# A change to a kernel

A Trainium2 kernel in raw Bass. Each change is traced through the code before it is run; then its result is given, and at the end why.

## The kernel

This version passes the check below. Parts that the changes do not touch are left out, as marked.

~~~python
from contextlib import ExitStack
import numpy as np
import concourse.bass as bass
from concourse import mybir
F32 = mybir.dt.float32
I32 = mybir.dt.int32
U32 = mybir.dt.uint32
ALU = mybir.AluOpType
ACT = mybir.ActivationFunctionType
AX_X = mybir.AxisListType.X
P = 128
EPS = 1e-5
FLT_MAX = float(np.finfo(np.float32).max)
NAN_TO_NUM_INF = 1e4
def gnn_moe_program(nc, x, src, dst, ew, conv, gate_w, gate_b, w1, b1, w2, b2, out):
    N, D = x.shape
    (E,) = src.shape
    NE, _, F = w1.shape
    H = D // P
    TILES = -(-N // P)
    TAIL = N - (TILES - 1) * P
    NPAD = TILES * P
# ... lines 23 to 37 stand in the diff
    ST = ESLOT // P
    ROW = 2 * D + 2
    FAR = 1 << 20
    assert CAP <= ESLOT
    XG = [(0, 6), (6, 12), (12, 18), (18, TILES)]
    h_dram = [nc.dram_tensor(f"h{l}", (N, D), F32, kind="Internal").ap() for l in range(2)]
    ebuf = nc.dram_tensor("expert_rows", (NE * ESLOT, ROW), F32, kind="Internal").ap()
    with ExitStack() as ctx:
        def sb(name, shape, dt=F32):
            return ctx.enter_context(nc.sbuf_tensor(name, shape, dt))
        def sem(name):
# ... lines 49 to 55 stand in the diff
        edges = aggT[:, :, :].rearrange("p h n -> p (h n)")
        GE = GROUPS * P
# ... lines 58 to 82 stand in the diff
        we1 = sb("we1", [P, 2, H, F])
        we2 = sb("we2", [P, 2, FT, D])
        be2 = sb("be2", [1, 2, D])
        st = sb("st", [P, TILES, 6])
        mv = sb("mv", [P, TILES, 2])
        sd = sb("sd", [P, TILES])
        sq = sb("sq", [P, TILES])
        rs = sb("rs", [P, TILES])
        bst = sb("bst", [P, H, NB, 6])
# ... lines 92 to 100 left out
        rank_i = sb("rank_i", [P, NE], I32)
        rank = sb("rank", [P, NE])
        base_i = sb("base_i", [P, NE], I32)
        base = sb("base", [P, NE])
# ... lines 105 to 108 left out
        tok_i = sb("tok_i", [P, TILES], I32)
        tok_f = sb("tok_f", [P, TILES])
# ... lines 111 to 113 left out
        inT = [b[:, FT * ESLOT:(FT + H) * ESLOT].rearrange("p (h s) -> p h s", h=H) for b in (xf, zf)]
        erow = [af[:, i * ST * ROW:(i + 1) * ST * ROW].rearrange("p (s r) -> p s r", s=ST) for i in range(2)]
        yv = af[:, 2 * ST * ROW:2 * ST * ROW + D]
# ... lines 117 to 123 stand in the diff
        meta_in = sem("meta_in")
        small_in = sem("small_in")
        consts = sem("consts")
        pads = sem("pads")
        tail_zero = sem("tail_zero")
        fill_ready = sem("fill_ready")
        filled = sem("filled")
        dve_chain = sem("dve_chain")
        meta_f = sem("meta_f")
        meta_rel = sem("meta_rel")
        pe_meta = sem("pe_meta")
        metaE_done = sem("metaE_done")
        var_ready = sem("var_ready")
        sqrt_done = sem("sqrt_done")
        rows_norm = sem("rows_norm")
        pe_tr = sem("pe_tr")
        tr_out = sem("tr_out")
        pe_h = sem("pe_h")
        h_out = sem("h_out")
        h_stored = sem("h_stored")
        staged = sem("staged")
        pool_go = sem("pool_go")
# ... lines 146 to 151 stand in the diff
        bvar_ready = sem("bvar_ready")
        bsqrt_done = sem("bsqrt_done")
        coef_ready = sem("coef_ready")
        y_out = sem("y_out")
        act_in = sem("act_in")
# ... lines 157 to 170 left out
        in_out = sem("in_out")
# ... lines 172 to 179 left out
        B2, G, B, BNG, BNB = range(5)
        VEC = NE * FT
        def vec(l, which, h=None):
            c = VEC + (l * 5 + which) * H
            return cols[:, c:c + H] if h is None else cols[:, c + h:c + h + 1]
# ... lines 185 to 191 stand in the diff
            xt = x[0:(TILES - 1) * P, :].rearrange("(t p) d -> p t d", p=P)
            for g, (a, b) in enumerate(XG):
                if b == TILES:
                    sp.wait_ge(tail_zero, 1)
                    sp.dma_start(rows[0:TAIL, TILES - 1, D:2 * D], x[(TILES - 1) * P:, :]).then_inc(x_in[g], 16)
                    b -= 1
                sp.dma_start(rows[:, a:b, D:2 * D], xt[:, a:b, :]).then_inc(x_in[g], 16)
            whole, rest = CHUNKS - 1 - (GROUPS - 1) * P, E - (CHUNKS - 1) * P
            sp.wait_ge(meta_zero, 4)
            for ap, to in ((src, metaI[:, 0]), (dst, metaI[:, 1]), (ew, metaF[:, 2])):
                g3, cut = (GROUPS - 1) * P * P, (CHUNKS - 1) * P
# ... lines 203 to 221 stand in the diff
                sp.dma_start(be2[:, e % 2, :], b2[e:e + 1, :]).then_inc(w_in[e % 2], 16)
            for l in range(2):
                ht = h_dram[l][0:(TILES - 1) * P, :].rearrange("(t p) d -> p t d", p=P)
                for a, b in XG:
                    sp.wait_ge(h_out, l * NP + -(-b // 2))
                    if b == TILES:
                        b -= 1
# ... lines 229 to 234 stand in the diff
            for a, b in XG:
                sp.wait_ge(x1_ready, -(-b // 2))
                if b == TILES:
                    b -= 1
                    sp.dma_start(out[b * P:, :], rows[0:TAIL, b, D:2 * D]).then_inc(x1_stored, 16)
                sp.dma_start(ot[:, a:b, :], rows[:, a:b, D:2 * D]).then_inc(x1_stored, 16)
            sp.wait_ge(dispatched, 16 * TILES)
            for e in range(NE):
                if e >= 2:
                    sp.wait_ge(y_ready, ST * (e - 1))
# ... lines 245 to 252 left out
        def _(pool):
# ... lines 254 to 260 left out
            nc.gpsimd.iota(base_i[:, :], [[ESLOT, NE]], base=0, channel_multiplier=0).then_inc(consts, 1)
            nc.gpsimd.iota(tok_i[:, :], [[P, TILES]], base=0, channel_multiplier=1).then_inc(consts, 1)
            nc.gpsimd.memset(ident[:, :], 0.0).then_inc(consts, 1)
            nc.gpsimd.memset(upper[:, :], 1.0).then_inc(consts, 1)
            nc.gpsimd.memset(ones[:, :], 1.0).then_inc(consts, 1)
            pool.wait_ge(consts, 8)
            nc.gpsimd.affine_select(out=ident[:, :], in_=ident[:, :], compare_op=ALU.not_equal, fill=1.0, base=0,
                                    pattern=[[-1, P]], channel_multiplier=1).then_inc(consts, 1)
            nc.gpsimd.affine_select(out=upper[:, :], in_=upper[:, :], compare_op=ALU.is_ge, fill=0.0, base=0,
                                    pattern=[[1, P]], channel_multiplier=-1).then_inc(consts, 1)
# ... lines 271 to 279 stand in the diff
                    for b in range(2):
                        pool.wait_ge(staged, i * 2 + (l * (BLOCKS + 1) + b + 1))
                        pool.sem_inc(pool_go, 1)
                        for k in range(BLOCK):
                            nc.gpsimd.indirect_dma_start(
# ... lines 285 to 290 stand in the diff
                    out=ebuf, out_offset=bass.IndirectOffsetOnAxis(ap=slot_i[:, t:t + 1], axis=0),
                    in_=rows[:, t, :], in_offset=None, bounds_check=NE * ESLOT - 1, oob_is_err=False,
                ).then_inc(dispatched, 16)
            pool.wait_ge(x1_stored, 16 * 5)
            for i in range(NE * ST):
                e, s = divmod(i, ST)
                pool.wait_ge(y_ready, i + 1)
                nc.gpsimd.indirect_dma_start(
                    out=out, out_offset=bass.IndirectOffsetOnAxis(ap=erow[e % 2][:, s, 2 * D:2 * D + 1].bitcast(I32), axis=0),
                    in_=yo[:, i % 4, :], in_offset=None, bounds_check=N - 1, oob_is_err=False,
                ).then_inc(y_sent[i % 4], 16)
# ... lines 302 to 317 stand in the diff
                    a = relT[:, g, :] if k == 1 else metaF[:, k, g, :]
# ... lines 319 to 372 stand in the diff
                pe.wait_ge(act_in, (NB + need) * H)
                if j >= 2:
                    pe.wait_ge(x1_ready, j - 1)
                for k in range(w):
                    for h in range(H):
# ... lines 378 to 385 stand in the diff
                    for h in range(H):
                        nc.tensor.matmul(o, aggT[:, h, (t + k) * P:(t + k + 1) * P], gw[:, h, :], start=(h == 0), stop=False)
                    mm = nc.tensor.matmul(o, ones[0:1, :], gb[:, :], start=False, stop=True)
            mm.then_inc(pe_gate, 1)
            pe.wait_ge(hot_ready, 1)
# ... lines 391 to 404 stand in the diff
                    n = e * FT + f
                    if n >= 3:
                        pe.wait_ge(hid_out, n - 2)
                    for h in range(H):
# ... lines 409 to 414 stand in the diff
                    if n >= 3:
                        pe.wait_ge(y_read, n - 2)
                    o = bank[5 + n % 3][:, 0:D]
                    for f in range(FT):
                        nc.tensor.matmul(o, hid[e % 2][:, f, s * P:(s + 1) * P], we2[:, e % 2, f, :], start=(f == 0), stop=False)
# ... lines 420 to 464 stand in the diff
                    act.wait_ge(coef_ready, 2 * l + k + 1)
                    for n in range(NB * H):
                        j, fo = divmod(n, H)
                        a = zT[:, fo, 512 * j:512 * j + WIDTH[j]]
                        if k == 0:
                            nc.scalar.activation(a, a, ACT.Relu, bias=bof[:, fo:fo + 1], scale=bsc[:, fo:fo + 1]).then_inc(y_out, 1)
                        elif l == 0:
                            nc.scalar.activation(a, a, ACT.Relu, bias=bof[:, fo:fo + 1], scale=bsc[:, fo:fo + 1]).then_inc(act_in, 1)
# ... lines 473 to 480 stand in the diff
                act.wait_ge(pe_in, e + 1)
                if e >= 2:
                    act.wait_ge(pe_y, ST * (e - 1))
                for h in range(H):
                    c = nc.scalar.copy(inT[e % 2][:, h, :], bank[h][:, :])
                c.then_inc(in_out, 1)
                for f in range(FT):
                    n = e * FT + f
                    act.wait_ge(pe_hid, n + 1)
                    nc.scalar.activation(hid[e % 2][:, f, 0:CAP], bank[2 + n % 3][:, 0:CAP], ACT.Relu,
                                         bias=expert_bias(e, f)).then_inc(hid_out, 1)
        @block.vector
        def _(dve):
            chain = [0]
            def then(ins):
# ... lines 496 to 585 stand in the diff
                    then(c)
                    nc.vector.tensor_scalar(bsd[:, :], bmv[:, :, 1], EPS, None, ALU.add).then_inc(bvar_ready, 1)
# ... lines 588 to 591 left out
                    nc.vector.tensor_tensor(bof[:, :], vec(l, (B, BNB)[k]), bms[:, :], ALU.subtract).then_inc(coef_ready, 1)
            dve.wait_ge(coef_ready, 4)
            for n in range(NB * H):
                j, fo = divmod(n, H)
# ... lines 596 to 608 left out
            def each(a):
                return a[:, :].rearrange("p (o e) -> p o e", o=1).broadcast_to([P, TILES, NE])
# ... lines 611 to 659 left out
    conv = []
# ... lines 661 to 681 left out
~~~

## The check

Each version is built for the chip and then run in the instruction-level simulator with its race detector on. The run must end, and the outputs must be finite and agree with the reference within bounds. A version can fail by a data race, a semaphore race, a deadlock, NaN or inf, wrong values, a read of memory that it has not written, or a refusal by the build. The simulator fills memory that was never written with NaN and refuses most reads of bytes that still belong to an earlier tile.

## Change 1, to the kernel above

~~~diff
--- before.py
+++ after.py
@@ -23,15 +23,17 @@
     CHUNKS = -(-E // P)
     GROUPS = -(-CHUNKS // P)
     CROSS = TILES - 1
-    SLOTS = CHUNKS + CROSS
-    BLOCK = 10
-    GROUP = 5
+    BLOCK = 8
+    GROUP = 4
     BODY = 2 * BLOCK
-    ITER = SLOTS // BODY
-    BLOCKS = SLOTS // BLOCK
-    NGROUP = SLOTS // GROUP
-    assert SLOTS % BODY == 0 and H == 2
+    ITER = CHUNKS // BODY
+    BLOCKS = CHUNKS // BLOCK
+    NGROUP = CHUNKS // GROUP
+    XGROUP = CROSS // GROUP
+    assert CHUNKS % BODY == 0 and CROSS % GROUP == 0 and H == 2
     NB = -(-N // 512)
+    EARLY = [-(-(CHUNKS * 512 * (j + 1) // N + 10) // BODY) for j in range(NB)]
+    EARLY = [i for i in EARLY if i <= ITER - 3]
     FT = F // P
     CAP = max(1, -(-5 * N // (4 * NE)))
     ESLOT = 512
@@ -49,7 +51,7 @@
             return ctx.enter_context(nc.semaphore(name))
         rows = sb("rows", [P, TILES, ROW])
         xnT = sb("xnT", [P, H, NPAD])
-        aggT = sb("aggT", [P, H, NPAD])
+        aggT = sb("aggT", [P, H, NPAD + P])
         zT = sb("zT", [P, H, NPAD])
         msgs = sb("msgs", [P, BODY, D])
         S = sb("S", [P, 2 * GROUP, P])
@@ -58,25 +60,31 @@
         metaI = edges[:, 0:2 * GE].bitcast(I32).rearrange("p (k g e) -> p k g e", k=2, e=P)
         metaF = edges[:, 2 * GE:5 * GE].rearrange("p (k g e) -> p k g e", k=3, e=P)
         relT = edges[:, 5 * GE:6 * GE].rearrange("p (g e) -> p g e", e=P)
-        metaE = sb("metaE", [P, 3, SLOTS + BLOCK])
+        metaE = sb("metaE", [P, 3, CHUNKS + BLOCK])
+        metaX = sb("metaX", [P, 3, CROSS])
+        idx_x = sb("idx_x", [P, CROSS], I32)
         idx_now = sb("idx_now", [P, 2, BLOCK], I32)
         relw_now = sb("relw_now", [P, 2, 2, BLOCK])
-        offs = sb("offs", [1, SLOTS], I32)
+        offs_f = sb("offs_f", [1, CHUNKS])
+        offs = sb("offs", [1, CHUNKS], I32)
+        late_f = sb("late_f", [1, NB + 1])
+        late_i = sb("late_i", [1, 1], I32)
         iota_i = sb("iota_i", [P, P], I32)
         iota_f = sb("iota_f", [P, P])
         bound_i = sb("bound_i", [P, CROSS], I32)
         bound = sb("bound", [P, CROSS])
-        le_first, gt_first, pick = (
+        gt_first, pick = (
             edges[:, 6 * GE + P + k * GROUPS * CROSS:6 * GE + P + (k + 1) * GROUPS * CROSS].rearrange("p (g u) -> p g u", g=GROUPS)
-            for k in range(3))
-        t0 = sb("t0", [P, GROUPS])
-        t0n = sb("t0n", [P, GROUPS])
+            for k in range(2))
+        nfar = sb("nfar", [P, GROUPS])
         ident = sb("ident", [P, P])
         upper = sb("upper", [P, P])
         ones = sb("ones", [P, P])
         wc = sb("wc", [P, 2, 2, H, D])
         b1row = sb("b1row", [1, 2, D])
         colsrc = edges[:, 6 * GE:6 * GE + P]
+        farW = edges[:, 7 * GE:8 * GE].rearrange("p (g e) -> p g e", e=P)
+        far = edges[:, 8 * GE:9 * GE].rearrange("p (g e) -> p g e", e=P)
         cols = sb("cols", [P, P])
         gw = sb("gw", [P, H, NE])
         gb = sb("gb", [1, NE])
@@ -117,7 +125,7 @@
         ymask = af[:, 2 * ST * ROW + D:2 * ST * ROW + 2 * D]
         ya = af[:, 2 * ST * ROW + 2 * D:2 * ST * ROW + 3 * D]
         yo = msgs[:, 0:4, :]
-        fill = msgs[:, 0:3, :].rearrange("p c d -> p (c d)")[:, 0:ROW]
+        fill = zT[:, 0, 0:ROW]
         bank = [ctx.enter_context(nc.psum_tensor(f"bank{i}", [P, 512], F32)) for i in range(8)]
         x_in = [sem(f"x_in{g}") for g in range(len(XG))]
         meta_zero = sem("meta_zero")
@@ -146,6 +154,14 @@
         got = [sem(f"got{j}") for j in range(BODY)]
         s_ready = sem("s_ready")
         p_ready = sem("p_ready")
+        late_ready = sem("late_ready")
+        pe_far = sem("pe_far")
+        x_got = sem("x_got")
+        x_s = sem("x_s")
+        x_p = sem("x_p")
+        x_acc = sem("x_acc")
+        x_z = sem("x_z")
+        x_zout = sem("x_zout")
         acc_done = sem("acc_done")
         pe_z = sem("pe_z")
         z_out = sem("z_out")
@@ -185,7 +201,7 @@
         PAIRS = [(2 * j, min(2, TILES - 2 * j)) for j in range(-(-TILES // 2))]
         NP = len(PAIRS)
         WIDTH = [min(512, N - 512 * j) for j in range(NB)]
-        ACC = GROUP + SLOTS
+        ACC = GROUP + CHUNKS
         block = ctx.enter_context(nc.Block())
         @block.sync
         def _(sp):
@@ -203,19 +219,6 @@
                 sp.dma_start(to[:, 0:GROUPS - 1, :], ap[0:g3].rearrange("(g c e) -> c g e", c=P, e=P)).then_inc(meta_in, 16)
                 sp.dma_start(to[0:whole, GROUPS - 1, :], ap[g3:cut].rearrange("(c e) -> c e", e=P)).then_inc(meta_in, 16)
                 sp.dma_start(to[whole:whole + 1, GROUPS - 1, 0:rest], ap[cut:E].rearrange("(c e) -> c e", c=1)).then_inc(meta_in, 16)
-            for l in range(2):
-                for k in range(2):
-                    sp.dma_start(wc[:, l, k], conv[l]["w1" if k == 0 else "w2"].rearrange("(h p) n -> p h n", p=P)).then_inc(small_in, 16)
-                sp.dma_start(b1row[:, l, :], conv[l]["b1"].rearrange("(a n) -> a n", a=1)).then_inc(small_in, 16)
-                for k, name in enumerate(("b2", "g", "b", "bng", "bnb")):
-                    r = VEC + (l * 5 + k) * H
-                    sp.dma_start(colsrc[r:r + H, :], conv[l][name].rearrange("(h p) -> h p", p=P)).then_inc(small_in, 16)
-            sp.dma_start(colsrc[0:NE * FT, :], b1.rearrange("e (f p) -> (e f) p", p=P)).then_inc(small_in, 16)
-            sp.dma_start(gw[:, :, :], gate_w.rearrange("(h p) n -> p h n", p=P)).then_inc(small_in, 16)
-            sp.dma_start(gb[:, :], gate_b.rearrange("(a n) -> a n", a=1)).then_inc(small_in, 16)
-            sp.wait_ge(fill_ready, 2)
-            for i in range(NE * ST):
-                sp.dma_start(ebuf[i * P:(i + 1) * P, :], fill).then_inc(filled, 16)
             def load_expert(e):
                 sp.dma_start(we1[:, e % 2], w1[e].rearrange("(h p) f -> p h f", p=P)).then_inc(w_in[e % 2], 16)
                 sp.dma_start(we2[:, e % 2], w2[e].rearrange("(f p) n -> p f n", p=P)).then_inc(w_in[e % 2], 16)
@@ -229,6 +232,9 @@
                         sp.dma_start(h_dram[l][b * P:, :], rows[0:TAIL, b, 0:D]).then_inc(h_stored, 16)
                     sp.dma_start(ht[:, a:b, :], rows[:, a:b, 0:D]).then_inc(h_stored, 16)
                 if l == 0:
+                    sp.wait_ge(fill_ready, 2)
+                    for i in range(NE * ST):
+                        sp.dma_start(ebuf[i * P:(i + 1) * P, :], fill).then_inc(filled, 16)
                     load_expert(0)
                     load_expert(1)
             ot = out[0:(TILES - 1) * P, :].rearrange("(t p) d -> p t d", p=P)
@@ -271,9 +277,9 @@
             nc.gpsimd.memset(fill, 0.0).then_inc(fill_ready, 1)
             pool.wait_ge(fill_ready, 1)
             nc.gpsimd.memset(fill[:, 2 * D:2 * D + 1].bitcast(I32), FAR).then_inc(fill_ready, 1)
-            nc.gpsimd.memset(metaE[:, :, SLOTS:], 0.0).then_inc(pads, 1)
+            nc.gpsimd.memset(metaE[:, :, CHUNKS:], 0.0).then_inc(pads, 1)
             nc.gpsimd.memset(zT[:, :, N:], 0.0).then_inc(pads, 1)
-            pool.wait_ge(filled, 16 * NE * ST)
+            late = None
             for l in range(2):
                 pool.wait_ge(h_stored, 16 * 5 * (l + 1))
                 with pool.Fori(0, ITER, 1) as i:
@@ -285,6 +291,21 @@
                                 out=msgs[:, b * BLOCK + k, :], out_offset=None, in_=h_dram[l],
                                 in_offset=bass.IndirectOffsetOnAxis(ap=idx_now[:, b, k:k + 1], axis=0),
                             ).then_inc(got[b * BLOCK + k], 16)
+                if late is None:
+                    pool.wait_ge(late_ready, 1)
+                    late = pool.value_load(late_i[0:1, 0:1], min_val=0, max_val=E + NB)
+                with pool.If(late > 0):
+                    pool.wait_ge(acc_done, (l + 1) * ACC)
+                    for u in range(CROSS):
+                        if u >= BODY and u % GROUP == 0:
+                            pool.wait_ge(x_acc, l * CROSS + u - BODY + GROUP)
+                        nc.gpsimd.indirect_dma_start(
+                            out=msgs[:, u % BODY, :], out_offset=None, in_=h_dram[l],
+                            in_offset=bass.IndirectOffsetOnAxis(ap=idx_x[:, u:u + 1], axis=0),
+                        ).then_inc(x_got, 16)
+                        if u % GROUP == GROUP - 1:
+                            pool.wait_ge(x_got, 16 * (l * CROSS + u + 1))
+            pool.wait_ge(filled, 16 * NE * ST)
             pool.wait_ge(slots_ready, 1)
             for t in range(TILES):
                 nc.gpsimd.indirect_dma_start(
@@ -302,16 +323,35 @@
         @block.tensor
         def _(pe):
             pe.wait_ge(consts, 10)
-            def rows_to_T(n, col0):
-                for j, (t, w) in enumerate(PAIRS):
-                    pe.wait_ge(rows_norm, n * TILES + t + w)
-                    if j >= 2:
-                        pe.wait_ge(tr_out, n * NP + j - 1)
+            def rows_to_T(n, j):
+                t, w = PAIRS[j]
+                pe.wait_ge(rows_norm, n * TILES + t + w)
+                if j >= 2:
+                    pe.wait_ge(tr_out, n * NP + j - 1)
+                for h in range(H):
+                    for k in range(w):
+                        mm = nc.tensor.transpose(bank[6 + j % 2][:, h * 256 + k * P:h * 256 + (k + 1) * P],
+                                                 rows[:, t + k, h * P:(h + 1) * P], ident[:, :])
+                mm.then_inc(pe_tr, 1)
+            def h_rows(l, j):
+                t, w = PAIRS[j]
+                if l == 0:
+                    pe.wait_ge(tr_out, j + 1)
+                else:
+                    pe.wait_ge(act_in, min(NB, -(-(t + w) * P // 512)) * H)
+                if j >= 2:
+                    pe.wait_ge(h_out, l * NP + j - 1)
+                for k in range(w):
+                    o = bank[4 + j % 2][:, k * D:(k + 1) * D]
                     for h in range(H):
-                        for k in range(w):
-                            mm = nc.tensor.transpose(bank[col0 + j % 2][:, h * 256 + k * P:h * 256 + (k + 1) * P],
-                                                     rows[:, t + k, h * P:(h + 1) * P], ident[:, :])
-                    mm.then_inc(pe_tr, 1)
+                        nc.tensor.matmul(o, (xnT, zT)[l][:, h, (t + k) * P:(t + k + 1) * P], wc[:, l, 0, h, :], start=(h == 0), stop=False)
+                    mm = nc.tensor.matmul(o, ones[0:1, :], b1row[:, l, :], start=False, stop=True)
+                mm.then_inc(pe_h, 1)
+            def z_block(j, fo, b):
+                for h in range(H):
+                    mm = nc.tensor.matmul(bank[b][:, 0:WIDTH[j]], wc[:, l, 1, h, fo * P:(fo + 1) * P],
+                                          aggT[:, h, 512 * j:512 * j + WIDTH[j]], start=(h == 0), stop=(h == H - 1))
+                return mm
             pe.wait_ge(meta_rel, 1)
             for k in range(3):
                 for g in range(GROUPS):
@@ -319,54 +359,74 @@
                     mm = nc.tensor.transpose(bank[k][:, g * P:(g + 1) * P], a, ident[:, :])
             for k in range(3):
                 for g in range(GROUPS):
-                    mm = nc.tensor.matmul(bank[3][:, k * 32:k * 32 + CROSS], metaF[:, k, g, :], pick[:, g, :],
+                    a = farW[:, g, :] if k == 2 else metaF[:, k, g, :]
+                    mm = nc.tensor.matmul(bank[3][:, k * 32:k * 32 + CROSS], a, pick[:, g, :],
                                           start=(g == 0), stop=(g == GROUPS - 1))
             for g in range(GROUPS):
-                mm = nc.tensor.matmul(bank[4][0:1, g * P:(g + 1) * P], t0n[:, g:g + 1], ident[:, :], start=True, stop=True)
+                nc.tensor.matmul(bank[3][0:1, 96:97], nfar[:, g:g + 1], ones[:, 0:1], start=(g == 0), stop=(g == GROUPS - 1))
+            for g in range(GROUPS):
+                nc.tensor.matmul(bank[4][0:1, g * P:(g + 1) * P], metaF[:, 1, g, 0:1], ident[:, :], start=True, stop=True)
             pe.wait_ge(small_in, 16 * 19)
-            mm = nc.tensor.transpose(bank[5][:, 0:P], colsrc, ident[:, :])
-            mm.then_inc(pe_meta, 1)
-            rows_to_T(0, 6)
+            nc.tensor.transpose(bank[5][:, 0:P], colsrc, ident[:, :]).then_inc(pe_meta, 1)
+            for j in range(NP + 2):
+                if j < NP:
+                    rows_to_T(0, j)
+                if j == 2:
+                    pe.wait_ge(metaE_done, 5)
+                if j >= 2:
+                    h_rows(0, j - 2)
+            late = None
             for l in range(2):
-                srcT = xnT if l == 0 else zT
-                for j, (t, w) in enumerate(PAIRS):
-                    if l == 0:
-                        pe.wait_ge(tr_out, j + 1)
-                    else:
-                        pe.wait_ge(act_in, min(NB, (t + w) * P // 512 + 1 if ((t + w) * P) % 512 else (t + w) * P // 512) * H)
-                    if j >= 2:
-                        pe.wait_ge(h_out, l * NP + j - 1)
-                    if j == 0:
-                        pe.wait_ge(metaE_done, 5)
-                    for k in range(w):
-                        o = bank[j % 2][:, k * D:(k + 1) * D]
-                        for h in range(H):
-                            nc.tensor.matmul(o, srcT[:, h, (t + k) * P:(t + k + 1) * P], wc[:, l, 0, h, :], start=(h == 0), stop=False)
-                        mm = nc.tensor.matmul(o, ones[0:1, :], b1row[:, l, :], start=False, stop=True)
-                    mm.then_inc(pe_h, 1)
-                pe.wait_ge(h_out, (l + 1) * NP)
-                with pe.Fori(0, ITER, 1) as i:
-                    for q in range(4):
-                        pe.wait_ge(s_ready, i * 4 + (l * (NGROUP + 1) + q + 1))
-                        pe.wait_ge(acc_done, i * (4 * GROUP) + (l * ACC + q * GROUP))
+                if l:
+                    for j in range(NP):
+                        h_rows(1, j)
+                for n, (a, b) in enumerate(zip([0] + EARLY, EARLY + [ITER])):
+                    with pe.Fori(a, b, 1) as i:
+                        for q in range(4):
+                            pe.wait_ge(s_ready, i * 4 + (l * (NGROUP + 1) + q + 1))
+                            pe.wait_ge(acc_done, i * (4 * GROUP) + (l * ACC + q * GROUP))
+                            for k in range(GROUP):
+                                j = q * GROUP + k
+                                pe.wait_ge(got[j], i * 16 + 16 * (l * ITER + 1))
+                                o = bank[2 * (q % 2) + k // 2]
+                                for h in range(H):
+                                    mm = nc.tensor.matmul(o[:, (k % 2) * 256 + h * P:(k % 2) * 256 + (h + 1) * P],
+                                                          msgs[:, j, h * P:(h + 1) * P], S[:, (q % 2) * GROUP + k, :],
+                                                          start=True, stop=True)
+                            mm.then_inc(p_ready, 1)
+                    if b < ITER:
+                        pe.wait_ge(acc_done, l * ACC + GROUP + b * BODY)
+                        for fo in range(H):
+                            if n >= 2:
+                                pe.wait_ge(z_out, l * NB * H + (n - 2) * H + fo + 1)
+                            z_block(n, fo, 4 + (n * H + fo) % 4).then_inc(pe_z, 1)
+                if late is None:
+                    pe.wait_ge(late_ready, 1)
+                    late = pe.value_load(late_i[0:1, 0:1], min_val=0, max_val=E + NB)
+                pe.wait_ge(acc_done, (l + 1) * ACC)
+                with pe.If(late > 0):
+                    for g in range(XGROUP):
+                        pe.wait_ge(x_s, l * XGROUP + g + 1)
+                        pe.wait_ge(x_got, 16 * (l * CROSS + (g + 1) * GROUP))
+                        if g:
+                            pe.wait_ge(x_acc, l * CROSS + g * GROUP)
                         for k in range(GROUP):
-                            j = q * GROUP + k
-                            pe.wait_ge(got[j], i * 16 + 16 * (l * ITER + 1))
-                            o = bank[3 * (q % 2) + k // 2]
+                            u = g * GROUP + k
                             for h in range(H):
-                                mm = nc.tensor.matmul(o[:, (k % 2) * 256 + h * P:(k % 2) * 256 + (h + 1) * P],
-                                                      msgs[:, j, h * P:(h + 1) * P], S[:, (q % 2) * GROUP + k, :],
-                                                      start=True, stop=True)
-                        mm.then_inc(p_ready, 1)
-                pe.wait_ge(acc_done, (l + 1) * ACC)
-                for n in range(NB * H):
-                    j, fo = divmod(n, H)
-                    if n >= 8:
-                        pe.wait_ge(z_out, l * NB * H + n - 7)
-                    for h in range(H):
-                        mm = nc.tensor.matmul(bank[n % 8][:, 0:WIDTH[j]], wc[:, l, 1, h, fo * P:(fo + 1) * P],
-                                              aggT[:, h, 512 * j:512 * j + WIDTH[j]], start=(h == 0), stop=(h == H - 1))
-                    mm.then_inc(pe_z, 1)
+                                mm = nc.tensor.matmul(bank[k // 2][:, (k % 2) * 256 + h * P:(k % 2) * 256 + (h + 1) * P],
+                                                      msgs[:, u % BODY, h * P:(h + 1) * P], S[:, k, :], start=True, stop=True)
+                        mm.then_inc(x_p, 1)
+                    pe.wait_ge(x_acc, (l + 1) * CROSS)
+                    pe.wait_ge(z_out, l * NB * H + len(EARLY) * H)
+                    for n in range(len(EARLY) * H):
+                        if n:
+                            pe.wait_ge(x_zout, l * len(EARLY) * H + n)
+                        z_block(n // H, n % H, 4).then_inc(x_z, 1)
+                    pe.wait_ge(x_zout, (l + 1) * len(EARLY) * H)
+                for n in range(len(EARLY) * H, NB * H):
+                    if n >= 4:
+                        pe.wait_ge(z_out, l * NB * H + n - 3)
+                    z_block(n // H, n % H, 4 + n % 4).then_inc(pe_z, 1)
                 pe.wait_ge(z_out, (l + 1) * NB * H)
             for j, (t, w) in enumerate(PAIRS):
                 need = min(NB, -(-(t + w) * P // 512))
@@ -378,8 +438,13 @@
                         mm = nc.tensor.transpose(bank[j % 2][:, k * D + h * P:k * D + (h + 1) * P],
                                                  zT[:, h, (t + k) * P:(t + k + 1) * P], ident[:, :])
                 mm.then_inc(pe_back, 1)
-            rows_to_T(1, 6)
-            for j, (t, w) in enumerate(PAIRS):
+            for j in range(NP + 2):
+                if j < NP:
+                    rows_to_T(1, j)
+                if j < 2:
+                    continue
+                j -= 2
+                t, w = PAIRS[j]
                 pe.wait_ge(tr_out, NP + j + 1)
                 for k in range(w):
                     o = bank[2][:, (t + k) * NE:(t + k + 1) * NE]
@@ -391,14 +456,14 @@
             hots = hot[:, :, :].rearrange("p t e -> p (t e)")
             nc.tensor.matmul(bank[3][:, 0:TILES * NE], upper[:, :], hots, start=True, stop=True)
             nc.tensor.matmul(bank[4][:, 0:TILES * NE], ones[:, :], hots, start=True, stop=True).then_inc(pe_rank, 1)
-            for e in range(NE):
+            def expert_in(e):
                 pe.wait_ge(erow_in[e % 2], 16 * (e // 2 + 1))
-                if e >= 1:
-                    pe.wait_ge(in_out, e)
                 for h in range(H):
                     for s in range(ST):
                         mm = nc.tensor.transpose(bank[h][:, s * P:(s + 1) * P], erow[e % 2][:, s, h * P:(h + 1) * P], ident[:, :])
                 mm.then_inc(pe_in, 1)
+            expert_in(0)
+            for e in range(NE):
                 pe.wait_ge(in_out, e + 1)
                 pe.wait_ge(w_in[e % 2], 48 * (e // 2 + 1))
                 for f in range(FT):
@@ -409,6 +474,8 @@
                         mm = nc.tensor.matmul(bank[2 + n % 3][:, 0:CAP], we1[:, e % 2, h, f * P:(f + 1) * P], inT[e % 2][:, h, 0:CAP],
                                               start=(h == 0), stop=(h == H - 1))
                     mm.then_inc(pe_hid, 1)
+                if e + 1 < NE:
+                    expert_in(e + 1)
                 pe.wait_ge(hid_out, (e + 1) * FT)
                 for s in range(ST):
                     n = e * ST + s
@@ -420,45 +487,91 @@
                     nc.tensor.matmul(o, ones[0:1, :], be2[:, e % 2, :], start=False, stop=True).then_inc(pe_y, 1)
         @block.scalar
         def _(act):
-            def layernorm_sqrt(n):
-                act.wait_ge(var_ready, n + 1)
-                nc.scalar.activation(sq[:, :], sd[:, :], ACT.Sqrt).then_inc(sqrt_done, 1)
-            def T_out(n, to, col0):
-                for j, (t, w) in enumerate(PAIRS):
-                    act.wait_ge(pe_tr, n * NP + j + 1)
-                    nc.scalar.copy(to[:, :, t * P:(t + w) * P],
-                                   bank[col0 + j % 2][:, :].rearrange("p (h n) -> p h n", h=H)[:, :, 0:w * P]).then_inc(tr_out, 1)
+            def layernorm_sqrt(n, g):
+                a, b = XG[g]
+                act.wait_ge(var_ready, n * len(XG) + g + 1)
+                nc.scalar.activation(sq[:, a:b], sd[:, a:b], ACT.Sqrt).then_inc(sqrt_done, 1)
+            def T_out(n, to, j):
+                t, w = PAIRS[j]
+                act.wait_ge(pe_tr, n * NP + j + 1)
+                nc.scalar.copy(to[:, :, t * P:(t + w) * P],
+                               bank[6 + j % 2][:, :].rearrange("p (h n) -> p h n", h=H)[:, :, 0:w * P]).then_inc(tr_out, 1)
+            def h_rows_out(l, j):
+                t, w = PAIRS[j]
+                act.wait_ge(pe_h, l * NP + j + 1)
+                nc.scalar.activation(rows[:, t:t + w, 0:D], bank[4 + j % 2][:, 0:w * D].rearrange("p (t d) -> p t d", t=w),
+                                     ACT.Relu).then_inc(h_out, 1)
+            def z_out_block(j, fo, b):
+                return nc.scalar.activation(zT[:, fo, 512 * j:512 * j + WIDTH[j]], bank[b][:, 0:WIDTH[j]], ACT.Identity,
+                                            bias=vec(l, B2, fo))
+            def norm_pairs(n, each):
+                layernorm_sqrt(n, 0)
+                for g in range(len(XG)):
+                    if g + 1 < len(XG):
+                        layernorm_sqrt(n, g + 1)
+                    for j in range(XG[g][0] // 2, -(-XG[g][1] // 2)):
+                        each(j)
             def stage(b, c0):
                 nc.scalar.copy(idx_now[:, b, :], metaE[:, 0, bass.ds(c0, BLOCK)])
                 nc.scalar.copy(relw_now[:, b, :, :], metaE[:, 1:3, bass.ds(c0, BLOCK)]).then_inc(staged, 1)
+            act.wait_ge(meta_zero, 4)
+            for l in range(2):
+                for k in range(2):
+                    act.dma_start(wc[:, l, k], conv[l]["w1" if k == 0 else "w2"].rearrange("(h p) n -> p h n", p=P)).then_inc(small_in, 16)
+                act.dma_start(b1row[:, l, :], conv[l]["b1"].rearrange("(a n) -> a n", a=1)).then_inc(small_in, 16)
+                for k, name in enumerate(("b2", "g", "b", "bng", "bnb")):
+                    r = VEC + (l * 5 + k) * H
+                    act.dma_start(colsrc[r:r + H, :], conv[l][name].rearrange("(h p) -> h p", p=P)).then_inc(small_in, 16)
+            act.dma_start(colsrc[0:NE * FT, :], b1.rearrange("e (f p) -> (e f) p", p=P)).then_inc(small_in, 16)
+            act.dma_start(gw[:, :, :], gate_w.rearrange("(h p) n -> p h n", p=P)).then_inc(small_in, 16)
+            act.dma_start(gb[:, :], gate_b.rearrange("(a n) -> a n", a=1)).then_inc(small_in, 16)
             act.wait_ge(meta_in, 16 * 9)
             nc.scalar.copy(metaF[:, 0:2], metaI[:, :]).then_inc(meta_f, 1)
-            layernorm_sqrt(0)
-            act.wait_ge(pe_meta, 1)
-            act.wait_ge(pads, 2)
-            for k in range(3):
-                nc.scalar.copy(metaE[:, k, 0:CHUNKS], bank[k][:, 0:CHUNKS]).then_inc(metaE_done, 1)
-            nc.scalar.copy(cols[:, :], bank[5][:, 0:P]).then_inc(metaE_done, 1)
-            T_out(0, xnT, 6)
+            def first_pair(j):
+                if j == 0:
+                    act.wait_ge(pe_meta, 1)
+                    act.wait_ge(pads, 1)
+                    for k in range(3):
+                        nc.scalar.copy(metaE[:, k, 0:CHUNKS], bank[k][:, 0:CHUNKS]).then_inc(metaE_done, 1)
+                    nc.scalar.copy(cols[:, :], bank[5][:, 0:P]).then_inc(metaE_done, 1)
+                T_out(0, xnT, j)
+                if j >= 2:
+                    h_rows_out(0, j - 2)
+            norm_pairs(0, first_pair)
+            h_rows_out(0, NP - 2)
+            h_rows_out(0, NP - 1)
+            late = None
             for l in range(2):
-                for j, (t, w) in enumerate(PAIRS):
-                    act.wait_ge(pe_h, l * NP + j + 1)
-                    nc.scalar.activation(rows[:, t:t + w, 0:D], bank[j % 2][:, 0:w * D].rearrange("p (t d) -> p t d", t=w),
-                                         ACT.Relu).then_inc(h_out, 1)
+                if l:
+                    for j in range(NP):
+                        h_rows_out(1, j)
                 act.wait_ge(metaE_done, 5)
                 stage(0, 0)
                 stage(1, BLOCK)
-                with act.Fori(0, ITER - 1, 1) as i:
-                    for b in range(2):
-                        act.wait_ge(acc_done, i * BODY + (l * ACC + GROUP + (b + 1) * BLOCK))
-                        stage(b, i * BODY + (b + 2) * BLOCK)
+                ends = [e + 1 for e in EARLY]
+                for n, (a, b) in enumerate(zip([0] + ends, ends + [ITER - 1])):
+                    with act.Fori(a, b, 1) as i:
+                        for k in range(2):
+                            act.wait_ge(acc_done, i * BODY + (l * ACC + GROUP + (k + 1) * BLOCK))
+                            stage(k, i * BODY + (k + 2) * BLOCK)
+                    if n < len(EARLY):
+                        if n == 0 and l == 0:
+                            act.wait_ge(filled, 16 * NE * ST)
+                        for fo in range(H):
+                            act.wait_ge(pe_z, l * NB * H + n * H + fo + 1)
+                            z_out_block(n, fo, 4 + (n * H + fo) % 4).then_inc(z_out, 1)
                 act.wait_ge(acc_done, l * ACC + GROUP + (BLOCKS - 1) * BLOCK)
-                stage(0, SLOTS)
-                for n in range(NB * H):
-                    j, fo = divmod(n, H)
+                stage(0, CHUNKS)
+                if late is None:
+                    act.wait_ge(late_ready, 1)
+                    late = act.value_load(late_i[0:1, 0:1], min_val=0, max_val=E + NB)
+                with act.If(late > 0):
+                    for n in range(len(EARLY) * H):
+                        act.wait_ge(x_z, l * len(EARLY) * H + n + 1)
+                        z_out_block(n // H, n % H, 4).then_inc(x_zout, 1)
+                for n in range(len(EARLY) * H, NB * H):
                     act.wait_ge(pe_z, l * NB * H + n + 1)
-                    nc.scalar.activation(zT[:, fo, 512 * j:512 * j + WIDTH[j]], bank[n % 8][:, 0:WIDTH[j]], ACT.Identity,
-                                         bias=vec(l, B2, fo)).then_inc(z_out, 1)
+                    z_out_block(n // H, n % H, 4 + n % 4).then_inc(z_out, 1)
                 for k in range(2):
                     act.wait_ge(bvar_ready, 2 * l + k + 1)
                     nc.scalar.activation(bsq[:, :], bsd[:, :], ACT.Sqrt).then_inc(bsqrt_done, 1)
@@ -473,8 +586,7 @@
                         else:
                             act.wait_ge(res_mul, n + 1)
                             nc.scalar.activation(a, a, ACT.Relu, bias=bof[:, fo:fo + 1]).then_inc(act_in, 1)
-            layernorm_sqrt(1)
-            T_out(1, aggT, 6)
+            norm_pairs(1, lambda j: T_out(1, aggT, j))
             act.wait_ge(lg_ready, 1)
             nc.scalar.activation(ex[:, :, :], lg[:, :, :], ACT.Exp).then_inc(exp_done, 1)
             for e in range(NE):
@@ -496,90 +608,130 @@
                 chain[0] += 1
                 ins.then_inc(dve_chain, 1)
                 dve.wait_ge(dve_chain, chain[0])
-            def layernorm(n, arrived):
-                for t in range(TILES):
-                    arrived(t)
-                    c = nc.vector.bn_stats(st[:, t, :], rows[:, t, D:2 * D])
+            def layernorm(n, arrived, between=lambda: None):
+                def normed(g):
+                    a, b = XG[g]
+                    dve.wait_ge(sqrt_done, n * len(XG) + g + 1)
+                    then(nc.vector.reciprocal(rs[:, a:b], sq[:, a:b]))
+                    for t in range(a, b):
+                        nc.vector.tensor_scalar(rows[:, t, 0:D], rows[:, t, D:2 * D], mv[:, t, 0:1], rs[:, t:t + 1],
+                                                ALU.subtract, ALU.mult).then_inc(rows_norm, 1)
+                for g, (a, b) in enumerate(XG):
+                    for t in range(a, b):
+                        arrived(t)
+                        c = nc.vector.bn_stats(st[:, t, :], rows[:, t, D:2 * D])
+                    then(c)
+                    for t in range(a, b):
+                        c = nc.vector.bn_aggr(mv[:, t, :], st[:, t, :])
+                    then(c)
+                    nc.vector.tensor_scalar(sd[:, a:b], mv[:, a:b, 1], EPS, None, ALU.add).then_inc(var_ready, 1)
+                    if g == 0:
+                        between()
+                    else:
+                        normed(g - 1)
+                normed(len(XG) - 1)
+            nc.vector.memset(rows[:, TILES - 1, D:2 * D], 0.0).then_inc(tail_zero, 1)
+            def edges_prepared():
+                dve.wait_ge(consts, 10)
+                nc.vector.tensor_copy(iota_f[:, :], iota_i[:, :])
+                nc.vector.tensor_copy(rank[:, :], rank_i[:, :])
+                nc.vector.tensor_copy(base[:, :], base_i[:, :])
+                nc.vector.tensor_copy(tok_f[:, :], tok_i[:, :])
+                nc.vector.tensor_copy(rows[:, :, 2 * D].bitcast(I32), tok_i[:, :])
+                then(nc.vector.tensor_copy(bound[:, :], bound_i[:, :]))
+                dve.wait_ge(meta_f, 1)
+                for g in range(GROUPS):
+                    nc.vector.tensor_scalar(gt_first[:, g, :], bound[:, :], metaF[:, 1, g, 0:1], None, ALU.is_gt)
+                    c = nc.vector.tensor_scalar(relT[:, g, :], metaF[:, 1, g, :], metaF[:, 1, g, 0:1], None, ALU.subtract)
                 then(c)
-                for t in range(TILES):
-                    c = nc.vector.bn_aggr(mv[:, t, :], st[:, t, :])
-                then(c)
-                nc.vector.tensor_scalar(sd[:, :], mv[:, :, 1], EPS, None, ALU.add).then_inc(var_ready, 1)
-                dve.wait_ge(sqrt_done, n + 1)
-                then(nc.vector.reciprocal(rs[:, :], sq[:, :]))
-                for t in range(TILES):
-                    nc.vector.tensor_scalar(rows[:, t, 0:D], rows[:, t, D:2 * D], mv[:, t, 0:1], rs[:, t:t + 1],
-                                            ALU.subtract, ALU.mult).then_inc(rows_norm, 1)
-            nc.vector.memset(rows[:, TILES - 1, D:2 * D], 0.0).then_inc(tail_zero, 1)
-            dve.wait_ge(consts, 10)
-            nc.vector.tensor_copy(iota_f[:, :], iota_i[:, :])
-            nc.vector.tensor_copy(rank[:, :], rank_i[:, :])
-            nc.vector.tensor_copy(base[:, :], base_i[:, :])
-            nc.vector.tensor_copy(tok_f[:, :], tok_i[:, :])
-            nc.vector.tensor_copy(rows[:, :, 2 * D].bitcast(I32), tok_i[:, :])
-            then(nc.vector.tensor_copy(bound[:, :], bound_i[:, :]))
-            dve.wait_ge(meta_f, 1)
-            for g in range(GROUPS):
-                nc.vector.tensor_scalar(le_first[:, g, :], bound[:, :], metaF[:, 1, g, 0:1], None, ALU.is_le)
-                c = nc.vector.tensor_scalar(gt_first[:, g, :], bound[:, :], metaF[:, 1, g, 0:1], None, ALU.is_gt)
-            then(c)
-            for g in range(GROUPS):
-                nc.vector.scalar_tensor_tensor(out=pick[:, g, :], in0=bound[:, :], scalar=metaF[:, 1, g, P - 1:P],
-                                               in1=gt_first[:, g, :], op0=ALU.is_le, op1=ALU.mult)
-            then(nc.vector.tensor_reduce(t0[:, :], le_first[:, :, :], AX_X, ALU.add))
-            then(nc.vector.tensor_scalar(t0n[:, :], t0[:, :], float(P), None, ALU.mult))
-            for g in range(GROUPS):
-                c = nc.vector.tensor_scalar(relT[:, g, :], metaF[:, 1, g, :], t0n[:, g:g + 1], None, ALU.subtract)
-            c.then_inc(meta_rel, 1)
-            seen = [0]
+                for g in range(GROUPS):
+                    nc.vector.scalar_tensor_tensor(out=pick[:, g, :], in0=bound[:, :], scalar=metaF[:, 1, g, P - 1:P],
+                                                   in1=gt_first[:, g, :], op0=ALU.is_le, op1=ALU.mult)
+                nc.vector.tensor_scalar(farW, metaF[:, 2], 0.0, None, ALU.not_equal)
+                then(nc.vector.tensor_scalar(far, relT, float(P), None, ALU.is_ge))
+                then(nc.vector.tensor_tensor(farW, farW, far, ALU.mult))
+                then(nc.vector.tensor_reduce(nfar[:, :], farW, AX_X, ALU.add))
+                nc.vector.tensor_tensor(farW, metaF[:, 2], far, ALU.mult).then_inc(meta_rel, 1)
             def x_arrived(t):
                 g = next(g for g, (a, b) in enumerate(XG) if a <= t < b)
                 if XG[g][0] == t:
                     dve.wait_ge(x_in[g], 32 if XG[g][1] == TILES else 16)
-            layernorm(0, x_arrived)
+            layernorm(0, x_arrived, edges_prepared)
             dve.wait_ge(pe_meta, 1)
             dve.wait_ge(metaE_done, 4)
-            dve.wait_ge(pads, 2)
-            nc.vector.tensor_copy(metaE[:, 0, CHUNKS:SLOTS], bank[3][:, 0:CROSS])
-            nc.vector.tensor_tensor(metaE[:, 1, CHUNKS:SLOTS], bank[3][:, 32:32 + CROSS], bound[:, :], ALU.subtract)
-            nc.vector.tensor_copy(metaE[:, 2, CHUNKS:SLOTS], bank[3][:, 64:64 + CROSS])
-            nc.vector.tensor_copy(offs[:, 0:CHUNKS], bank[4][0:1, 0:CHUNKS])
-            nc.vector.tensor_copy(offs[:, CHUNKS:], bound[0:1, :]).then_inc(metaE_done, 1)
+            nc.vector.tensor_copy(idx_x[:, :], bank[3][:, 0:CROSS])
+            nc.vector.tensor_tensor(metaX[:, 1, :], bank[3][:, 32:32 + CROSS], bound[:, :], ALU.subtract)
+            nc.vector.tensor_copy(metaX[:, 2, :], bank[3][:, 64:64 + CROSS])
+            nc.vector.tensor_copy(late_f[:, NB:], bank[3][0:1, 96:97])
+            nc.vector.tensor_copy(offs[:, :], bank[4][0:1, 0:CHUNKS])
+            nc.vector.tensor_copy(offs_f[:, :], bank[4][0:1, 0:CHUNKS]).then_inc(metaE_done, 1)
+            dve.wait_ge(metaE_done, 5)
+            nc.vector.memset(late_f[:, len(EARLY):NB], 0.0)
+            for j, i in enumerate(EARLY):
+                c = nc.vector.tensor_scalar(late_f[:, j:j + 1], offs_f[:, i * BODY:i * BODY + 1], 512.0 * (j + 1), None, ALU.is_lt)
+            then(c)
+            then(nc.vector.tensor_reduce(late_f[:, 0:1], late_f[:, :], AX_X, ALU.add))
+            nc.vector.tensor_copy(late_i[:, :], late_f[:, 0:1]).then_inc(late_ready, 1)
+            dve.wait_ge(late_ready, 1)
+            late = dve.value_load(late_i[0:1, 0:1], min_val=0, max_val=E + NB)
             def build_S(half, q):
                 b, c0 = (q // 2) % 2, (q % 2) * GROUP
                 for k in range(GROUP):
                     c = nc.vector.tensor_scalar(S[:, half * GROUP + k, :], iota_f[:, :], relw_now[:, b, 0, c0 + k:c0 + k + 1],
                                                 relw_now[:, b, 1, c0 + k:c0 + k + 1], ALU.is_equal, ALU.mult)
                 c.then_inc(s_ready, 1)
+            def stats(j, fo):
+                return nc.vector.bn_stats(bst[:, fo, j, :], zT[:, fo, 512 * j:512 * j + WIDTH[j]])
             for l in range(2):
                 if l:
                     dve.wait_ge(pe_z, l * NB * H)
                 nc.vector.memset(aggT[:, :, :], 0.0).then_inc(acc_done, GROUP)
                 dve.wait_ge(staged, l * (BLOCKS + 1) + 1)
                 build_S(0, 0)
-                with dve.Fori(0, ITER, 1) as i:
-                    for q in range(4):
-                        dve.wait_ge(p_ready, i * 4 + (l * NGROUP + q))
-                        if q % 2:
-                            dve.wait_ge(staged, i * 2 + (l * (BLOCKS + 1) + (q + 1) // 2 + 1))
-                        build_S((q + 1) % 2, q + 1)
-                        _, at = nc.values_load_multi_w_load_instructions(
-                            offs[0:1, bass.ds(i * BODY + q * GROUP, GROUP)], engines=[mybir.EngineType.DVE],
-                            min_val=0, max_val=NPAD - P, skip_runtime_bounds_check_because="multiples of 128 counted from the tiles")
-                        dve.wait_ge(p_ready, i * 4 + (l * NGROUP + q + 1))
+                ends = [e + 2 for e in EARLY]
+                for n, (a, b) in enumerate(zip([0] + ends, ends + [ITER])):
+                    with dve.Fori(a, b, 1) as i:
+                        for q in range(4):
+                            dve.wait_ge(p_ready, i * 4 + (l * NGROUP + q))
+                            if q % 2:
+                                dve.wait_ge(staged, i * 2 + (l * (BLOCKS + 1) + (q + 1) // 2 + 1))
+                            build_S((q + 1) % 2, q + 1)
+                            _, at = nc.values_load_multi_w_load_instructions(
+                                offs[0:1, bass.ds(i * BODY + q * GROUP, GROUP)], engines=[mybir.EngineType.DVE],
+                                min_val=0, max_val=N - 1, skip_runtime_bounds_check_because="dst lies in [0, N)")
+                            dve.wait_ge(p_ready, i * 4 + (l * NGROUP + q + 1))
+                            for k in range(GROUP):
+                                dve.wait_ge(acc_done, i * BODY + (l * ACC + GROUP + q * GROUP + k))
+                                a = aggT[:, :, bass.ds(at[k], P)]
+                                o = bank[2 * (q % 2) + k // 2][:, (k % 2) * 256:(k % 2 + 1) * 256].rearrange("p (h n) -> p h n", h=H)
+                                nc.vector.tensor_tensor(a, a, o, ALU.add).then_inc(acc_done, 1)
+                    if n < len(EARLY):
+                        for fo in range(H):
+                            dve.wait_ge(z_out, l * NB * H + n * H + fo + 1)
+                            stats(n, fo)
+                with dve.If(late > 0):
+                    dve.wait_ge(acc_done, (l + 1) * ACC)
+                    for g in range(XGROUP):
+                        if g:
+                            dve.wait_ge(x_p, l * XGROUP + g)
                         for k in range(GROUP):
-                            dve.wait_ge(acc_done, i * BODY + (l * ACC + GROUP + q * GROUP + k))
-                            a = aggT[:, :, bass.ds(at[k], P)]
-                            o = bank[3 * (q % 2) + k // 2][:, (k % 2) * 256:(k % 2 + 1) * 256].rearrange("p (h n) -> p h n", h=H)
-                            nc.vector.tensor_tensor(a, a, o, ALU.add).then_inc(acc_done, 1)
+                            u = g * GROUP + k
+                            c = nc.vector.tensor_scalar(S[:, k, :], iota_f[:, :], metaX[:, 1, u:u + 1], metaX[:, 2, u:u + 1],
+                                                        ALU.is_equal, ALU.mult)
+                        c.then_inc(x_s, 1)
+                        dve.wait_ge(x_p, l * XGROUP + g + 1)
+                        for k in range(GROUP):
+                            u = g * GROUP + k
+                            a = aggT[:, :, (u + 1) * P:(u + 2) * P]
+                            o = bank[k // 2][:, (k % 2) * 256:(k % 2 + 1) * 256].rearrange("p (h n) -> p h n", h=H)
+                            nc.vector.tensor_tensor(a, a, o, ALU.add).then_inc(x_acc, 1)
+                    for n in range(len(EARLY) * H):
+                        dve.wait_ge(x_zout, l * len(EARLY) * H + n + 1)
+                        stats(n // H, n % H)
                 for k in range(2):
-                    for n in range(NB * H):
-                        j, fo = divmod(n, H)
-                        if k == 0:
-                            dve.wait_ge(z_out, l * NB * H + n + 1)
-                        else:
-                            dve.wait_ge(y_out, l * NB * H + n + 1)
-                        c = nc.vector.bn_stats(bst[:, fo, j, :], zT[:, fo, 512 * j:512 * j + WIDTH[j]])
+                    for n in range(0 if k else len(EARLY) * H, NB * H):
+                        dve.wait_ge(y_out if k else z_out, l * NB * H + n + 1)
+                        c = stats(n // H, n % H)
                     then(c)
                     for fo in range(H):
                         c = nc.vector.bn_aggr(bmv[:, fo, :], bst[:, fo, :, :].rearrange("p j s -> p (j s)"))
~~~

### Trace

1. Hunks, in order.
 - Sizes: BLOCK 10 to 8, GROUP 5 to 4, ITER, BLOCKS and NGROUP counted from CHUNKS; new XGROUP and EARLY; a new assert.
 - Buffers: aggT grows by P columns; metaE shrinks; metaX, idx_x, offs_f, late_f, late_i, nfar, farW and far appear; le_first, t0 and t0n go; `fill` moves from msgs to zT.
 - Semaphores: late_ready, pe_far, x_got, x_s, x_p, x_acc, x_z, x_zout.
 - SP: small loads leave for the Scalar queue; the ebuf fill moves after the l == 0 stores.
 - Pool: the `filled` wait moves to after the gathers; a conditional gather into msgs is added.
 - PE: rows_to_T becomes per pair (banks 6, 7); h_rows uses banks 4, 5 and is interleaved two pairs behind; messages use banks 0 to 3; early z blocks use banks 4 to 7; a late If; expert_in prefetch.
 - Scalar: layernorm_sqrt per XG group; norm_pairs; first_pair; split staging loops; the pads wait falls from 2 to 1.
 - Vector: layernorm per XG group with `between`; edges_prepared; late flag; split accumulation loops; late If.

2. Sizes. `assert CHUNKS % BODY == 0 and CROSS % GROUP == 0 and H == 2` needs CHUNKS a multiple of 16 and CROSS a multiple of 4. N and E are not printed, so whether the assert holds cannot be computed here. The old assert, (CHUNKS + CROSS) % 20 == 0, is compatible with it, for example 256 and 24. No refusal follows from the printed lines.

3. Start-up, Vector side. XG has four groups, (0,6), (6,12), (12,18), (18,TILES). Running `layernorm(0, x_arrived, edges_prepared)` by hand:
 - g=0: statistics, var_ready 1, then `between()`, which ends with meta_rel 1.
 - g=1: var_ready 2, then `normed(0)`, waiting for sqrt_done 1, giving rows_norm 6.
 - g=2: var_ready 3, then `normed(1)`, waiting for sqrt_done 2, giving rows_norm 12.
 - g=3: var_ready 4, then `normed(2)`, waiting for sqrt_done 3.
 - After the loop: `normed(3)`, waiting for sqrt_done 4.
 Only after all this come `dve.wait_ge(pe_meta, 1)`, `dve.wait_ge(metaE_done, 4)` and the copy `nc.vector.tensor_copy(offs_f[:, :], ...).then_inc(metaE_done, 1)`.
 So the Vector increment of metaE_done needs sqrt_done 4.

4. Who else increments metaE_done? On Scalar, first_pair(0) runs `for k in range(3): ... .then_inc(metaE_done, 1)` and one copy of cols, so 3 + 1 = 4. The fifth can only be the Vector one of step 3. No other increment is printed.

5. Start-up, PE side. It waits for consts and meta_rel, does the metadata, waits for `small_in, 16 * 19`, and raises pe_meta. The count is 2 × (2 + 1 + 5) + 3 = 19, so that closes; the Scalar queue issues them after meta_zero 4, which SP also waits on. Then `for j in range(NP + 2)`:
 - j=0: rows_to_T(0,0), needs rows_norm 2.
 - j=1: rows_to_T(0,1), needs rows_norm 4.
 - j=2: rows_to_T(0,2), needs rows_norm 6 and tr_out 1; then `if j == 2: pe.wait_ge(metaE_done, 5)`; then h_rows(0,0), which raises pe_h to 1.
 So pe_h 1 needs metaE_done 5.

6. Start-up, Scalar side. `norm_pairs(0, first_pair)`:
 - `layernorm_sqrt(n, 0)`: needs var_ready 1, gives sqrt_done 1.
 - g=0: `layernorm_sqrt(n, 1)`: needs var_ready 2, gives sqrt_done 2. Then `for j in range(XG[g][0] // 2, -(-XG[g][1] // 2))` is range(0, 3), so j = 0, 1, 2.
 - j=0: pe_meta 1, pads 1, four metaE_done increments, T_out(0), tr_out 1.
 - j=1: T_out(1), tr_out 2.
 - j=2: T_out(2), tr_out 3, then `if j >= 2: h_rows_out(0, j - 2)`, which runs `act.wait_ge(pe_h, l * NP + j + 1)` = pe_h 1.
 Only at g=1 does `layernorm_sqrt(n, 2)` come, giving sqrt_done 3.

7. Do these three close a cycle? Scalar sits at pe_h ≥ 1 with sqrt_done at 2. PE sits at metaE_done ≥ 5 with the count at 4. Vector sits in normed(2) at sqrt_done ≥ 3, before its metaE_done increment. Scalar waits for PE, PE for Vector, Vector for Scalar.

8. Can an engine get past by running a later instruction first? A wait is an instruction in the engine's own stream. The Trainium skill states that the Scalar and Vector queues are strict FIFO and that PE's only reordering is pulling LDWEIGHTS ahead, so the sqrt of group 2 cannot overtake the pe_h wait on Scalar. Could pe_h be raised elsewhere? Its printed increment is only in h_rows, whose first call is behind the metaE_done wait. Could sqrt_done be raised elsewhere? Only layernorm_sqrt. The cycle depends on no timing and on neither N nor E, since XG[0] is fixed at (0, 6).

9. Remaining places, briefly.
 - `fill` in zT: Scalar waits for `filled, 16 * NE * ST` before the first early z_out_block, which protects the DMA source if EARLY is non-empty.
 - Pads: zT[:, :, N:] is the second increment, and Scalar now waits only for 1 while Vector's wait for 2 is gone. PE's l == 1 read of the tail columns is tied to that memset only through later Pool gathers. Whether that suffices for the detector is open, but it lies after the stall.
 - Accumulation split, EARLY value e: Vector runs through trip e+1, Scalar stages through trip e, PE stops before trip e for z_block. Vector's trip e+1, q=3 needs staged 2e+5, which Scalar supplies after z_out; z_out needs only pe_z, and that needs acc_done through trip e-1. That part has no cycle.
 - Banks: messages use 2·(q%2) + k//2, banks 0 to 3, and early z uses 4 to 7. They do not meet.

10. Weighing. The stall in steps 3 to 7 comes in the first layernorm, before any h row is produced, and is certain on every schedule. The pads question and the unseen sizes come later or stay unsettled. The forecast is that Scalar, PE and Vector will wait on each other at pe_h 1, metaE_done 5 and sqrt_done 3, and the run will not end.

Verdict before the run: it deadlocks (chance of passing: 3 in 100).

### Result

The version deadlocked.

~~~text
DeadlockException: Deadlock detected!
simulate(): machine quiescent with 29 timeline(s) still parked — deadlock:
  core 0 I-221: parked on SemWait { wait: SyncWait { sync_type: semaphore, id: 124, ant_name: Some("h_stored"), wait_mode: sem_ge_imm, wait_value: Some(80), wait_reg: None }, receive_overhead_ns: 8 }
  core 0 I-3228: parked on SemWait { wait: SyncWait { sync_type: semaphore, id: 122, ant_name: Some("pe_h"), wait_mode: sem_ge_imm, wait_value: Some(1), wait_reg: None }, receive_overhead_ns: 8 }
  core 0 I-4332: parked on SemWait { wait: SyncWait { sync_type: semaphore, id: 118, ant_name: Some("sqrt_done"), wait_mode: sem_ge_imm, wait_value: Some(3), wait_reg: None }, receive_overhead_ns: 7 }
[cut]
~~~

## Trying a fix

Step 7 found this cycle: the message parks `pe_h` at 1 and `sqrt_done` at 3; `h_stored` at 80 only follows, and `metaE_done` 5 lies beyond the cut. The repair must bring Vector's `bank[3]` and `bank[4]` copies between `normed(0)` and `normed(2)`; the interleaving and banks then stay.

~~~diff
--- before.py
+++ after.py
@@ -609,5 +609,5 @@
                 ins.then_inc(dve_chain, 1)
                 dve.wait_ge(dve_chain, chain[0])
-            def layernorm(n, arrived, between=lambda: None):
+            def layernorm(n, arrived, between=lambda g: None):
                 def normed(g):
                     a, b = XG[g]
@@ -626,8 +626,7 @@
                     then(c)
                     nc.vector.tensor_scalar(sd[:, a:b], mv[:, a:b, 1], EPS, None, ALU.add).then_inc(var_ready, 1)
-                    if g == 0:
-                        between()
-                    else:
+                    if g:
                         normed(g - 1)
+                    between(g)
                 normed(len(XG) - 1)
             nc.vector.memset(rows[:, TILES - 1, D:2 * D], 0.0).then_inc(tail_zero, 1)
@@ -657,13 +656,19 @@
                 if XG[g][0] == t:
                     dve.wait_ge(x_in[g], 32 if XG[g][1] == TILES else 16)
-            layernorm(0, x_arrived, edges_prepared)
-            dve.wait_ge(pe_meta, 1)
-            dve.wait_ge(metaE_done, 4)
-            nc.vector.tensor_copy(idx_x[:, :], bank[3][:, 0:CROSS])
-            nc.vector.tensor_tensor(metaX[:, 1, :], bank[3][:, 32:32 + CROSS], bound[:, :], ALU.subtract)
-            nc.vector.tensor_copy(metaX[:, 2, :], bank[3][:, 64:64 + CROSS])
-            nc.vector.tensor_copy(late_f[:, NB:], bank[3][0:1, 96:97])
-            nc.vector.tensor_copy(offs[:, :], bank[4][0:1, 0:CHUNKS])
-            nc.vector.tensor_copy(offs_f[:, :], bank[4][0:1, 0:CHUNKS]).then_inc(metaE_done, 1)
+            def edges_copied():
+                dve.wait_ge(pe_meta, 1)
+                dve.wait_ge(metaE_done, 4)
+                nc.vector.tensor_copy(idx_x[:, :], bank[3][:, 0:CROSS])
+                nc.vector.tensor_tensor(metaX[:, 1, :], bank[3][:, 32:32 + CROSS], bound[:, :], ALU.subtract)
+                nc.vector.tensor_copy(metaX[:, 2, :], bank[3][:, 64:64 + CROSS])
+                nc.vector.tensor_copy(late_f[:, NB:], bank[3][0:1, 96:97])
+                nc.vector.tensor_copy(offs[:, :], bank[4][0:1, 0:CHUNKS])
+                nc.vector.tensor_copy(offs_f[:, :], bank[4][0:1, 0:CHUNKS]).then_inc(metaE_done, 1)
+            def between(g):
+                if g == 0:
+                    edges_prepared()
+                elif g == 1:
+                    edges_copied()
+            layernorm(0, x_arrived, between)
             dve.wait_ge(metaE_done, 5)
             nc.vector.memset(late_f[:, len(EARLY):NB], 0.0)
~~~

Vector now waits for `metaE_done` 4 after `var_ready` 2 and `normed(0)`. Scalar reaches those four copies with `sqrt_done` 2, and PE's `pe_meta` needs only `meta_rel` and the small loads, so the fifth increment arrives before Scalar needs `var_ready` 3. No buffer or count changes. The remaining risk is a fault the stall hid: the `zT` pad memset has lost its direct `pads` wait of 2, and the split loops and late branches have not yet run. Chance of passing: 69 in 100.

The patched version failed with a data race.

~~~text
RaceCondition: Single-core race (core 0)
READ(zT) without proper synchronization with prior op WRITE(zT) which is Pool instruction #23, but this READ is only synchronized with Pool instructions through #22.
Prior Instruction I-218 :  PL Memset out=[dt.float32@zT_set+3125:[[6400, 128], [3200, 2], [1, 75]]] mode=Const constant=0  update:S[pads]++1
Current Instruction I-1699 :  PE Matmult wait:S[h_out]>=24 out=[dt.float32@bank4_set:[[512, 128], [1, 256]]] in=[dt.float32@wc_set+1024:[[2048, 128], [1, 256]], dt.float32@zT_set+3072:[[6400, 128], [1, 128]]] start_tensor_calc=True stop_tensor_calc=False tile_size=(128, 128) tile_position=(0, 0) 
~~~

### A second try, on top of the first

The first fault is gone: PE ran past `h_out` 24 into `h_rows(1, ...)`, and a race that the stall hid now shows. Pool #23 is `nc.gpsimd.memset(zT[:, :, N:], 0.0)`, the second `pads` increment; #22 is the `metaE` memset, the first. I-1699 reads `zT` from offset 3072 for 128 columns, and the memset covers 75 columns from 3125. Change 1 lowered Scalar's `pads` wait from 2 to 1 and dropped Vector's wait for 2, so only #22 reaches PE; the gathers' `got` counts do not bring #23. A repair must order that memset before every later access to those columns of `zT`. Restoring 2 on Scalar does so: `metaE_done` carries it to PE and Vector, and it also covers Scalar's own later writes through `hid`, which a wait on PE would cover only indirectly.

~~~diff
--- before.py
+++ after.py
@@ -531,5 +531,5 @@
                 if j == 0:
                     act.wait_ge(pe_meta, 1)
-                    act.wait_ge(pads, 1)
+                    act.wait_ge(pads, 2)
                     for k in range(3):
                         nc.scalar.copy(metaE[:, k, 0:CHUNKS], bank[k][:, 0:CHUNKS]).then_inc(metaE_done, 1)
~~~

Scalar increments `metaE_done` after `pads` 2, and PE waits for 5 of it before any `h_rows`, so Pool #23 then precedes I-1699. Pool waits on nothing from Scalar before its two memsets, so no cycle arises. The wait cannot run short, since `pads` has exactly two printed increments. What remains is the part after this read: layer 1, the late branch, and the expert phase with `expert_in` one expert ahead. Chance of passing: 83 in 100.

The patched version passed the check.

The run confirms that the cycle is gone and that Scalar's wait for both pads clears the race; the patched version was not run on a chip. The patch cures both. It gives up letting Scalar start its metadata copies before the `zT` memset; a wait ahead of layer 1's `h_rows` would also order the read. The first try's "must bring" is too strong: the copies could also follow `var_ready` 2 ahead of `normed(0)`, and issuing all four Sqrts on Scalar before the first `first_pair` would break the cycle too. Two points of the second try rest on left-out lines: that `hid` lies partly in `zT`, and that nothing in Pool's lines 254 to 260 waits for Scalar.

## Why change 1 failed

An in-order stream cannot pass a wait whose increment, followed through the other engines, depends on an increment that the same stream issues only after that wait. Before the change, Scalar issued the first layernorm's one Sqrt and every `T_out` of it before any `pe_h` wait.

A wait for one increment does not order what a second increment signals; either the count must ask for both, or another wait or an explicit drain must order the access. Scalar's and Vector's old waits for both pads protected the tail of `zT`.

These rules come from the code and the race message. A chip would hang on the cycle too (not run).

The trace in hindsight. Steps 3 to 7 decided the result, and the message bears out their `pe_h` 1 and `sqrt_done` 3; PE at `metaE_done` 5 is not in the printed part.

Step 9 is false in "z_out needs only pe_z, and that needs acc_done through trip e-1". Scalar first finishes its staging loop, whose last trip, e, waits for `acc_done` through trip e, and the first block of l == 0 also waits for `filled`. Vector runs through trip e+1, so no cycle follows.

The pads doubt that step 9 left open was a real fault: the first try's run raced there, and the patched version restores the wait for 2. The size doubt in step 2 is settled: the version built and ran.

To carry over. When work is interleaved across engines in groups, list for each engine the waits ahead of its next increment and follow them round. When a wait is lowered, check which accesses the increments it no longer counts were protecting.
